# A change to a kernel

A Trainium2 kernel in raw Bass. Each change is traced through the code before it is run; then its result is given, and at the end why.

## The inputs

From the reference program:

~~~python
kernel_name = 'mk_decoder_preln_d1_seqx_r8_f8a738'
~~~

The reference program's inputs, by name, type and shape:

~~~text
x: float32 [16, 64, 256]
ctx_2048: float32 [16, 64, 256]
mask_BxS2_bk0: bool [16, 64]
L0_attn_Wq: float32 [256, 256]
L0_attn_bq: float32 [256]
L0_attn_Wk: float32 [256, 256]
L0_attn_bk: float32 [256]
L0_attn_Wv: float32 [256, 256]
L0_attn_bv: float32 [256]
L0_attn_Wo: float32 [256, 256]
L0_attn_bo: float32 [256]
L0_ffn_up_kernel: float32 [256, 1024]
L0_ffn_up_bias: float32 [1024]
L0_ffn_down_kernel: float32 [1024, 256]
L0_ffn_down_bias: float32 [256]
~~~

## The kernel

This version passes the check below. Parts that the changes do not touch are left out, as marked.

~~~python
from contextlib import ExitStack
import concourse.bass as bass
from concourse import mybir
F32 = mybir.dt.float32
F32R = mybir.dt.float32r
BF16 = mybir.dt.bfloat16
F16 = mybir.dt.float16
U32 = mybir.dt.uint32
U16 = mybir.dt.uint16
U8 = mybir.dt.uint8
ALU = mybir.AluOpType
ACT = mybir.ActivationFunctionType
AX_X = mybir.AxisListType.X
P = 128
B, S, E = 16, 64, 256
H = 16
D = E // H
F = 1024
TILES = B * S // P
HALF = TILES // 2
HT = HALF * P
EC = E // P
HC = P // D
UNITS = TILES * EC
FC = F // P
BLOCK = 32
KB = P // BLOCK
LN_EPS = 1e-5
ACT_SCALE = 1024.0
MASKED = -1e30
OTHER_ROW = -2e30
# ... lines 32 to 44 stand in the diff
        add("stats", (n, t), "dve", 0.9, before)
        add("rstd", (n, t), "pool", 0.5, [("stats", (n, t))])
        reused = [("turn", (n, t - len(ring)))] if t >= len(ring) else []
        add("norm", (n, t), "dve", 0.35, [("rstd", (n, t))] + reused)
        last = ("low", (t,)) if n == LN3 else ("turn_copy", (n, t))
        add("turn", (n, t), "pe", 0.45, [("norm", (n, t))], [ln_bank(n, t)], last)
# ... lines 51 to 56 stand in the diff
            layer_norm(LN1, t, [])
            add("add_bo", (t,), "pool", 0.65, [("norm", (LN1, t))])
# ... lines 59 to 67 stand in the diff
            add("v_own", (h, pair), "dve", 0.8, [("v_copy", (h, pair)), ("prepare", ())])
        add("v_move", (h,), "sp", 2.5, [("v_copy", (h, 1))] + ([("v_spread", (0,))] if h else []))
        add("v_spread", (h,), "act", 1.0, [("v_move", (h,)), ("prepare", ())])
    add("prepare", (), "pool", 9.0, [("rstd", (LN1, HALF - 1))])
    add("qk_bias", (), "dve", 0.4, [("stats", (LN1, 1))])
# ... lines 73 to 79 stand in the diff
        add("exp", (u,), "act", 0.55, [("centre", (u,))])
        add("sum", (u,), "dve", 0.95, [("exp", (u,))])
        add("normalise", (u,), "pool", 1.05, [("sum", (u,))])
# ... lines 83 to 92 left out
        reused = [("x_prob_T", (t - 2,))] if t >= 2 else [("x_table", ())]
# ... lines 94 to 103 left out
    for m in (UP, DOWN):
# ... lines 105 to 108 left out
        parts = 2 if m == UP else 1
        for j in range(parts):
            add("scale_T", (m, j), "pe", 0.45, [("binade", (m,))], [6], ("scale_copy", (m, j)))
            add("scale_copy", (m, j), "act", 0.5, [("scale_T", (m, j))])
        for s in range(4):
# ... lines 114 to 138 stand in the diff
    table = stages()
    names = {}
    for name, at in table:
# ... lines 142 to 146 left out
    for key, (_, _, after, _, _) in table.items():
# ... lines 148 to 156 left out
    ended, bank_reader, free_at = {}, {}, {}
    left = {key: len(after) for key, (_, _, after, _, _) in table.items()}
    ready = {key for key in table if not left[key]}
    order = []
    while ready:
# ... lines 162 to 168 stand in the diff
        engine = table[first][0]
        limit = starts[first] + patience
        key = max((k for k in starts if table[k][0] == engine and starts[k] <= limit), key=lambda k: way[k])
        _, us, _, banks, read_by = table[key]
# ... lines 173 to 185 left out
def decoder_layer(nc, x, ctx, ctx_by_feature, ctx_mask, Wq_T, bq, Wk_T, bk, Wv_T, bv, Wo_T, bo, W_up, W_up_T,
                  b_up, W_down, W_down_T, b_down, ident_heads, alibi, block_of_row, out):
    order = schedule()
    with ExitStack() as stack:
        def sb(name, shape, dt=F32):
            return stack.enter_context(nc.sbuf_tensor(name, shape, dt))
        def sem(name):
            return stack.enter_context(nc.semaphore(name))
        x_sb = sb("x_sb", [P, TILES, E])
# ... lines 195 to 204 left out
        b_up_sb = sb("b_up_sb", [P, FC])
        bo_all = sb("bo_all", [P, E])
        b_down_all = sb("b_down_all", [P, E])
        mask_u8 = sb("mask_u8", [P, TILES, S], U8)
        x_mask = sb("x_mask", [P, TILES, P], BF16)
        valid = sb("valid", [P, TILES])
        stats = sb("stats", [P, 3, TILES, 6])
        mean_var = sb("mean_var", [P, 3, TILES, 2])
        var_eps = sb("var_eps", [P, 3, TILES])
        rstd = sb("rstd", [P, 3, TILES])
        minus_half = sb("minus_half", [P, 1])
        xn = sb("xn", [P, 6, E])
        xn_T = sb("xn_T", [P, TILES, E])
# ... lines 218 to 224 stand in the diff
        rows_f = s_sb[0:BLOCK, 0:2, :].rearrange("p r n -> p (r n)")
        s_max = sb("s_max", [P, UNITS, HC])
        s_sum = sb("s_sum", [P, UNITS, HC])
# ... lines 228 to 237 left out
        raw = sb("raw", [P, 2 * F])
        amax = sb("amax", [P, 2, 64])
# ... lines 240 to 251 stand in the diff
        w_loaded = [sem(f"w_loaded{m}") for m in range(4)]
        bqk_loaded = sem("bqk_loaded")
        b_up_loaded = sem("b_up_loaded")
        rows_loaded = sem("rows_loaded")
        bias_loaded = sem("bias_loaded")
        mask_loaded = sem("mask_loaded")
        alibi_loaded = sem("alibi_loaded")
        ctx_loaded = sem("ctx_loaded")
        raw_loaded = sem("raw_loaded")
# ... lines 261 to 267 left out
        var_ready = [sem(f"var_ready{i}") for i in range(3)]
        rstd_ready = [sem(f"rstd_ready{i}") for i in range(3)]
        xn_ready = [sem(f"xn_ready{i}") for i in range(3)]
        xn_turned = [sem(f"xn_turned{i}") for i in range(3)]
        xn_copied = [sem(f"xn_copied{i}") for i in range(3)]
        xn_low_ready = sem("xn_low_ready")
# ... lines 274 to 279 stand in the diff
        scores_ready, scores_added = sem("scores_ready"), sem("scores_added")
        max_ready, centred = sem("max_ready"), sem("centred")
        exp_ready, inv_ready = sem("exp_ready"), sem("inv_ready")
        probs_ready = sem("probs_ready")
        probs_turned, probs_copied = sem("probs_turned"), sem("probs_copied")
        pv_ready, pv_copied = sem("pv_ready"), sem("pv_copied")
        bo_added, b_down_added = sem("bo_added"), sem("b_down_added")
        out_proj_ready, x1_ready = sem("out_proj_ready"), sem("x1_ready")
        x_scores_ready, x_scores_masked = sem("x_scores_ready"), sem("x_scores_masked")
        x_max_ready, x_exp_ready = sem("x_max_ready"), sem("x_exp_ready")
        x_probs_turned, x_probs_copied = sem("x_probs_turned"), sem("x_probs_copied")
        x_read_ready, x2_ready, x_scale_ready = sem("x_read_ready"), sem("x2_ready"), sem("x_scale_ready")
        amax_ready = sem("amax_ready")
        binade_ready = sem("binade_ready")
        scale_turned, scale_copied = sem("scale_turned"), sem("scale_copied")
        scale_spread, scale_ready = sem("scale_spread"), sem("scale_ready")
        quantised = sem("quantised")
# ... lines 297 to 303 stand in the diff
        raw_down = raw[:, :].rearrange("p (c n) -> p c n", c=FC)
        v2_rows = v2[:, :, :, :, :].rearrange("p (t b) g j d -> p t b g j d", b=2)
        block = stack.enter_context(nc.Block())
        def load_x_wait(eng, t):
            eng.wait_ge(x_loaded[min(t, HALF)], 16)
        def half_tokens(h, c):
            return xn_T[:, h * HALF:(h + 1) * HALF, c * P:(c + 1) * P]
        @block.sync
        def _(sp):
            for t in range(HALF):
# ... lines 314 to 326 stand in the diff
                    sp.wait_ge(v_copied, 2 * (h + 1))
                    if h == 1:
# ... lines 329 to 342 stand in the diff
                        sp.wait_ge(amax_ready, 8)
                        sp.dma_start(raw_down, W_down.rearrange("(c p) n -> p c n", p=P)).then_inc(raw_loaded, 16)
                if stage == "store":
                    t, = at
                    sp.wait_ge(final_ready, t + 1)
                    sp.dma_start(out_tiles[t], x_sb[:, t, :]).then_inc(stored, 16)
            sp.wait_ge(stored, 16 * TILES)
# ... lines 350 to 363 stand in the diff
                pool.wait_ge(rows_loaded, 16)
                pool.tensor_copy(rows[:, :], rows_f).then_inc(rows_ready, 1)
            def add_bo(t):
                pool.wait_ge(bias_loaded, 32)
# ... lines 368 to 377 stand in the diff
                    prepare()
                if stage == "add_bo":
                    add_bo(*at)
                if stage == "add_down":
                    t, = at
                    pool.wait_ge(xn_ready[LN3], t + 1)
                    pool.tensor_tensor(x_sb[:, t, :], x_sb[:, t, :], b_down_all[:, :], ALU.add).then_inc(
# ... lines 385 to 398 left out
        def _(act):
# ... lines 400 to 405 left out
            for stage, at in order:
                if stage == "turn_copy":
# ... lines 408 to 410 left out
                    if n == LN3:
                        act.activation(xn_T16[:, t, 0:E], b[:, 0:E], ACT.Copy, scale=ACT_SCALE).then_inc(
                            xn_copied[n], 1)
                    else:
                        act.activation(xn_T[:, t, :], b[:, 0:E], ACT.Copy).then_inc(xn_copied[n], 1)
                if stage == "q_copy":
                    h, c = at
                    act.wait_ge(qk_bias_ready, 2 + EC)
# ... lines 419 to 429 stand in the diff
                    last.then_inc(k2_ready[c], 1)
                if stage == "v_copy":
                    h, pair = at
# ... lines 433 to 442 stand in the diff
                    act.wait_ge(v2_zeroed, 1)
                    act.wait_ge(v_loaded[h], 32)
                    for b in range(2):
                        j = 1 - b
                        act.activation(v2_rows[j * S:(j + 1) * S, h * HALF:(h + 1) * HALF, b, :, j, :],
                                       v_moved[j * S:(j + 1) * S, :, :].rearrange("p t (g d) -> p t g d", d=D),
                                       ACT.Copy).then_inc(v2_moved, 1)
# ... lines 450 to 471 left out
                if stage == "x_prob_copy":
# ... lines 473 to 476 left out
                    act.activation(xp_T[:, t % 2, :], bank[6][:, 0:P], ACT.Copy).then_inc(x_probs_copied, 1)
                if stage == "scale_copy":
# ... lines 479 to 482 left out
                    act.activation(scale_T[0:n_blocks, first:first + width], bank[6][0:n_blocks, 0:width],
                                   ACT.Copy, scale=0.25).then_inc(scale_copied, 1)
# ... lines 485 to 502 stand in the diff
            def step(instruction):
                steps[0] += 1
                instruction.then_inc(dve_step, 1)
                dve.wait_ge(dve_step, steps[0])
            def qk_bias():
                dve.wait_ge(bqk_loaded, 48)
                dve.wait_ge(const_loaded, 16)
                dve.tensor_scalar(bq_scaled[:, :], bqkv[:, 0, :], D ** -0.5, None, ALU.mult).then_inc(qk_bias_ready, 1)
                for c in range(EC):
                    dve.tensor_scalar(bk_masked[:, c, :], head_mask, bqkv[:, 1, c:c + 1], None,
# ... lines 513 to 542 stand in the diff
                if stage == "stats":
# ... lines 544 to 546 left out
                    elif n == LN2:
                        dve.wait_ge(x1_ready, t + 1)
# ... lines 549 to 557 stand in the diff
                    ring = XN_RING[n]
                    if t >= len(ring):
                        dve.wait_ge(xn_turned[n], t - len(ring) + 1)
                    dve.tensor_scalar(xn[:, ring[t % len(ring)], :], x_sb[:, t, :], mean_var[:, n, t, 0:1],
                                      rstd[:, n, t:t + 1], ALU.subtract, ALU.mult).then_inc(xn_ready[n], 1)
                if stage == "low":
                    t, = at
                    dve.wait_ge(xn_copied[LN3], t + 1)
# ... lines 566 to 580 stand in the diff
                    dve.wait_ge(v_copied, 2 * h + pair + 1)
                    for b in range(2):
                        own = slice(b * S, (b + 1) * S)
                        t = h * HALF + 2 * pair
                        dst = v2_rows[own, t:t + 2, b, :, b, :]
                        dve.tensor_copy(dst, bank[v_bank(h, pair)][own, :].rearrange(
                            "p (t g j d) -> p t g j d", t=2, j=2, d=D)[:, :, :, b, :]).then_inc(v2_own, 1)
# ... lines 588 to 652 left out
                if stage == "binade":
                    m, = at
                    dve.wait_ge(amax_ready, 4 * m + 4)
                    step(dve.tensor_scalar(amax_floor[:, m, :], amax[:, m, :], 1e-30, None, ALU.max))
# ... lines 657 to 691 stand in the diff
                                            ident)
                    last.then_inc(xn_turned[n], 1)
                if stage in ("q", "k"):
                    h, c = at
                    m = WQ if stage == "q" else WK
# ... lines 697 to 705 stand in the diff
                    last.then_inc(q_ready if stage == "q" else k_ready, 1)
                if stage == "v":
# ... lines 708 to 714 stand in the diff
                                             xn_T[:, HALF * h + 2 * pair + j, i * P:(i + 1) * P], w_T[:, WV, i, :],
                                             start=(i == 0), stop=(i == EC - 1))
                    last.then_inc(v_ready, 1)
                if stage == "scores":
                    u, = at
# ... lines 720 to 727 stand in the diff
                                         k2[:, c, :, tok], start=True, stop=True)
                    last.then_inc(scores_ready, 1)
# ... lines 730 to 736 stand in the diff
                if stage == "pv":
                    u, = at
                    t, c = divmod(u, EC)
# ... lines 740 to 746 stand in the diff
                            last = pe.matmul(dst[g * 32:(g + 1) * 32, b * S:(b + 1) * S],
                                             v2[:, 2 * t + b, pair, :, :].rearrange("p j d -> p (j d)"),
                                             p_T[:, u % 2, g, b * S:(b + 1) * S], start=True, stop=True,
                                             skip_group_check=True)
                    last.then_inc(pv_ready, 1)
                if stage == "out_proj":
# ... lines 753 to 759 stand in the diff
                    last.then_inc(out_proj_ready, 1)
                if stage == "x_scores":
# ... lines 762 to 768 stand in the diff
                    last.then_inc(x_scores_ready, 1)
# ... lines 770 to 787 stand in the diff
                        last = pe.transpose(dst[0:n_blocks, i * P:(i + 1) * P],
                                            binade[:, m, n * n_blocks:(n + 1) * n_blocks], ident)
                    last.then_inc(scale_turned, 1)
                if stage == "spread":
# ... lines 792 to 798 stand in the diff
                                         scale_T[0:EC * KB, part * 512:(part + 1) * 512], start=True, stop=True)
                    else:
                        for i in range(2):
                            c = 2 * s + i
                            last = pe.matmul(dst[:, i * E:(i + 1) * E], rows[:, c * P:(c + 1) * P],
                                             scale_T[:, F:F + E], start=True, stop=True)
# ... lines 805 to 840 stand in the diff
    return 6
def qk_bank(kind, h, c):
    if h == 0:
        return (0 if kind == "q" else 2) + c
    return 5 if kind == "q" else 7
def v_bank(h, pair):
    return 5 if h == 1 or pair == 0 else 7
# ... lines 848 to 867 left out
    row = np.arange(P)
# ... lines 869 to 874 left out
    bias = -slopes[:, None, None] * np.abs(k - q).astype(np.float32)[None]
    bias = np.where(k > q, np.float32(MASKED), bias)
    alibi = np.ascontiguousarray(bias.transpose(1, 0, 2).reshape(S, H * S).astype(np.float32))
    weight_row = np.arange(FC * P)
    block_of_row = (weight_row[None, :] // BLOCK == np.arange(FC * KB)[:, None]).astype(np.float32)
# ... lines 880 to 895 left out
~~~

## The check

Each version is built for the chip and then run in the instruction-level simulator with its race detector on. The run must end, and the outputs must be finite and agree with the reference within bounds. A version can fail by a data race, a semaphore race, a deadlock, NaN or inf, wrong values, a read of memory that it has not written, or a refusal by the build. The simulator fills memory that was never written with NaN and refuses most reads of bytes that still belong to an earlier tile.

## Change 1, to the kernel above

~~~diff
--- before.py
+++ after.py
@@ -32,13 +32,18 @@
 ROUNDER = 96.0
 EXPONENT16 = 0x7F80
 S_RING = 5
-H_RING = 3
+GT = 2
+GROUPS = TILES // GT
+GN = GT * P
+GELU_RING = 4
+H_RING = 5
 LN1, LN2, LN3 = range(3)
 UP, DOWN = range(2)
 WQ, WK, WV, WO = range(4)
 def stages():
     table = {}
     def add(name, at, engine, us, after=(), banks=(), read_by=None):
+        read_by = [read_by] if isinstance(read_by, tuple) else list(read_by or [])
         table[(name, at)] = (engine, us, list(after), tuple(banks), read_by)
     def layer_norm(n, t, before):
         ring = XN_RING[n]
@@ -51,6 +56,7 @@
         add("turn_copy", (n, t), "act", 0.35, [("turn", (n, t))])
         if n == LN3:
             add("low", (t,), "dve", 0.4, [("turn_copy", (n, t))])
+    keys = {}
     for h in range(2):
         tiles = range(h * HALF, (h + 1) * HALF)
         for t in tiles:
@@ -59,9 +65,14 @@
         turned = [("turn_copy", (LN1, t)) for t in tiles]
         for c in range(EC):
             add("q", (h, c), "pe", 1.75, turned, [qk_bank("q", h, c)], ("q_copy", (h, c)))
-            add("q_copy", (h, c), "act", 0.6, [("q", (h, c))])
-            add("k", (h, c), "pe", 1.75, turned, [qk_bank("k", h, c)], ("k_copy", (h, c)))
-            add("k_copy", (h, c), K_ENGINE[h, c], 5.2, [("k", (h, c))])
+            add("q_copy", (h, c), "act", 0.6, [("q", (h, c)), ("qk_bias", ())])
+            copies = [("k_copy", (h, c))] * (K_HEADS[h, c] > 0) + [("k_rest", (h, c))] * (K_HEADS[h, c] < HC)
+            add("k", (h, c), "pe", 1.75, turned, [qk_bank("k", h, c)], copies)
+            if K_HEADS[h, c] > 0:
+                add("k_copy", (h, c), "act", 0.66 * K_HEADS[h, c], [("k", (h, c)), ("qk_bias", ())])
+            if K_HEADS[h, c] < HC:
+                add("k_rest", (h, c), "dve", 0.73 * (HC - K_HEADS[h, c]), [("k", (h, c)), ("qk_bias", ())])
+            keys[h, c] = copies
         for pair in range(2):
             add("v", (h, pair), "pe", 1.75, turned[:2 * pair + 2], [v_bank(h, pair)], ("v_own", (h, pair)))
             add("v_copy", (h, pair), "act", 0.8, [("v", (h, pair))] + ([("v_move", (0,))] if h else []))
@@ -73,7 +84,7 @@
     for u in range(UNITS):
         t, c = divmod(u, EC)
         h = t // HALF
-        add("scores", (u,), "pe", 1.75, [("q_copy", (h, c)), ("k_copy", (h, c))], [u % 2], ("add_max", (u,)))
+        add("scores", (u,), "pe", 1.75, [("q_copy", (h, c))] + keys[h, c], [u % 2], ("add_max", (u,)))
         reused = [("prob_T", (u - S_RING,))] if u >= S_RING else [("prepare", ())]
         add("add_max", (u,), "dve", 1.4, [("scores", (u,))] + reused)
         add("centre", (u,), "pool", 1.05, [("add_max", (u,))])
@@ -114,25 +125,28 @@
             i = 4 * m + s
             add("spread", (i,), "pe", 0.25, [("scale_copy", (m, parts - 1)), ("prepare", ())], [7],
                 ("spread_copy", (i,)))
-            add("spread_copy", (i,), "act", 0.5, [("spread", (i,))] + ([("quant", (i - 1,))] if i else []))
-            add("quant", (i,), "dve", 3.4, [("spread_copy", (i,)), ("reload", (2 * m,)), ("q", (1, 1)), ("k", (1, 1))])
+            reused = [("quant", (i // 2 - 2,))] if i >= 4 else []
+            add("spread_copy", (i,), "act", 0.5, [("spread", (i,))] + reused)
+        for s in range(2):
+            j = 2 * m + s
+            add("quant", (j,), "dve", 4.8, [("spread_copy", (2 * j + 1,)), ("reload", (2 * m,)), ("q", (1, 1)), ("k", (1, 1))])
     add("reload", (0,), "sp", 5.0, [("amax", (UP, 3))])
-    add("reload", (1,), "sp", 5.0, [("quant", (3,))])
+    add("reload", (1,), "sp", 5.0, [("quant", (1,))])
     add("reload", (2,), "sp", 5.0, [("amax", (DOWN, 3))])
-    for h in range(2):
+    for g in range(GROUPS):
+        tiles = range(g * GT, (g + 1) * GT)
         for f in range(FC):
-            i = FC * h + f
-            lows = [("low", (t,)) for t in range(h * HALF, (h + 1) * HALF)]
-            add("up", (i,), "pe", 0.9, lows + [("quant", (3,))], [i % 2], ("gelu", (i,)))
-            add("gelu", (i,), "act", 0.6, [("up", (i,))] + ([("split", (i - 2,))] if i >= 2 else []))
-            reused = [("down", (i - H_RING,))] if i >= H_RING else []
-            add("split", (i,), "dve", 1.1, [("gelu", (i,))] + reused)
-            free = []
-            if f == 0:
-                free = [("final", (HALF - 1,))] if h else [("prob_copy", (UNITS - 2,)), ("prob_copy", (UNITS - 1,))]
-            add("down", (i,), "pe", 0.9, [("split", (i,)), ("quant", (7,))] + free)
-        for t in range(h * HALF, (h + 1) * HALF):
-            add("final", (t,), "dve", 0.4, [("down", (FC * h + FC - 1,)), ("add_down", (t,))])
+            i = FC * g + f
+            lows = [("low", (t,)) for t in tiles]
+            add("up", (i,), "pe", 0.45, lows + [("quant", (1,))], [i % 2], ("gelu", (i,)))
+            reused = [("split", (i - GELU_RING,))] if i >= GELU_RING else []
+            reused += [("down", (i - H_RING,))] if i >= H_RING else []
+            add("gelu", (i,), "act", 0.75, [("up", (i,)), ("quant", (3,))] + reused)
+            add("split", (i,), "dve", 0.4, [("gelu", (i,))])
+            banks = [2 + g % 2] if f == 0 else []
+            add("down", (i,), "pe", 0.45, [("split", (i,))], banks, ("final", (tiles[-1],)))
+        for t in tiles:
+            add("final", (t,), "dve", 0.4, [("down", (FC * g + FC - 1,)), ("add_down", (t,))])
             add("store", (t,), "sp", 1.0, [("final", (t,))])
     return table
 def schedule(hop=0.15, patience=0.3):
@@ -162,7 +176,7 @@
         starts = {}
         for key in ready:
             engine, _, after, banks, _ = table[key]
-            readers = [bank_reader[b] for b in banks if b in bank_reader]
+            readers = [r for b in banks for r in bank_reader.get(b, [])]
             if all(r in ended for r in readers):
                 starts[key] = max([free_at.get(engine, 0.0)] + [ended[o] + hop for o in after + readers])
         first = min(starts, key=lambda k: (starts[k], -way[k]))
@@ -218,7 +232,7 @@
         xn_T16 = xn_T[:, :, :].bitcast(F16)
         q_T = sb("q_T", [P, EC, B * S])
         k2 = sb("k2", [P, EC, HC, B * S])
-        v_out = sb("v_out", [P, HALF, 2, P])
+        v_out = sb("v_out", [P, HALF, P])
         v_moved = sb("v_moved", [P, HALF, P])
         v2 = sb("v2", [P, B, H // 2, 2, D])
         s_sb = sb("s_sb", [P, S_RING, HC * S])
@@ -240,12 +254,14 @@
         amax_floor = sb("amax_floor", [P, 2, 64])
         binade = sb("binade", [P, 2, 64])
         scale_T = sb("scale_T", [BLOCK, F + E], BF16)
-        q_scale, q_code, q_x, q_big, q_sum = [sb(f"q_{n}", [P, 512], BF16) for n in ("scale", "code", "x", "big", "sum")]
         w_up_q = w_T[:, WQ:WK + 1, :, :].rearrange("p m c e -> p m (c e)").bitcast(BF16)
         w_down_q = sb("w_down_q", [P, FC, E], F32R)
-        h_sb = k2[:, 0, 0:2, 0:HT]
-        h_hi = sb("h_hi", [P, H_RING, HT], F32R)
-        h_lo = sb("h_lo", [P, H_RING, HT], F32R)
+        h_sb = sb("h_sb", [P, GELU_RING, GN])
+        h_hi = sb("h_hi", [P, H_RING, GN], F32R)
+        h_lo = sb("h_lo", [P, H_RING, GN], F32R)
+        q_scale = sb("q_scale", [P, 2, 1024], BF16)
+        q_big = sb("q_big", [P, 1024], BF16)
+        q_x, q_code = [h_sb[:, 2 * i:2 * i + 2, :].rearrange("p r n -> p (r n)").bitcast(BF16) for i in range(2)]
         bank = [stack.enter_context(nc.psum_tensor(f"bank{i}", [P, 512], F32)) for i in range(8)]
         x_loaded = [sem(f"x_loaded{i}") for i in range(HALF + 1)]
         const_loaded = sem("const_loaded")
@@ -274,6 +290,7 @@
         q_ready, q_copied = sem("q_ready"), sem("q_copied")
         k_ready = sem("k_ready")
         k2_ready = [sem(f"k2_ready{c}") for c in range(EC)]
+        k2_rest_ready = [sem(f"k2_rest_ready{c}") for c in range(EC)]
         v_ready, v_copied = sem("v_ready"), sem("v_copied")
         v_loaded = [sem(f"v_loaded{h}") for h in range(2)]
         v2_own, v2_moved = sem("v2_own"), sem("v2_moved")
@@ -297,7 +314,7 @@
         up_ready, gelu_ready = sem("up_ready"), sem("gelu_ready")
         split_ready, down_ready = sem("split_ready"), sem("down_ready")
         final_ready, stored = sem("final_ready"), sem("stored")
-        dve_step = sem("dve_step")
+        dve_step, pool_step = sem("dve_step"), sem("pool_step")
         x_tiles = x.rearrange("(t b) s e -> t (b s) e", b=2)
         out_tiles = out.rearrange("(t b) s e -> t (b s) e", b=2)
         raw_up = raw[:, :].rearrange("p (c n) -> p c n", c=EC)
@@ -314,13 +331,21 @@
                 sp.dma_start(x_sb[:, t, :], x_tiles[t]).then_inc(x_loaded[t], 16)
             sp.dma_start(x_sb[:, HALF:TILES, :], x_tiles[HALF:TILES].rearrange("t p e -> p t e")).then_inc(
                 x_loaded[HALF], 16)
+            sp.dma_start(raw[:, :].rearrange("p (c k) -> p c k", c=FC),
+                         W_up_T.rearrange("(c p) k -> p c k", p=P)).then_inc(raw_loaded, 16)
+            sp.dma_start(rows_f, block_of_row).then_inc(rows_loaded, 16)
             for b in range(2):
                 sp.dma_start(alibi_sb[b * S:(b + 1) * S, :, :], alibi.rearrange("q (c n) -> q c n", c=EC)).then_inc(
                     alibi_loaded, 16)
-            sp.dma_start(raw[:, :].rearrange("p (c k) -> p c k", c=FC),
-                         W_up_T.rearrange("(c p) k -> p c k", p=P)).then_inc(raw_loaded, 16)
+            for row, everywhere in ((bo, bo_all), (b_down, b_down_all)):
+                sp.dma_start(everywhere[:, :], row.unsqueeze(0).broadcast_to([P, E])).then_inc(bias_loaded, 16)
+            for b in range(2):
+                sp.dma_start(mask_u8[b * S:(b + 1) * S, :, :],
+                             ctx_mask.rearrange("(t b) s -> b t s", b=2)[b].unsqueeze(0).broadcast_to([S, TILES, S])
+                             ).then_inc(mask_loaded, 16)
             sp.dma_start(ctx_T[:, :, :, :], ctx_by_feature).then_inc(ctx_loaded, 16)
             sp.dma_start(ctx_sb[:, :, :], ctx.rearrange("(t b) s e -> (b s) t e", b=2)).then_inc(ctx_loaded, 16)
+            sp.dma_start(b_up_sb[:, :], b_up).then_inc(b_up_loaded, 16)
             for stage, at in order:
                 if stage == "v_move":
                     h = at[0]
@@ -329,14 +354,14 @@
                         sp.wait_ge(v2_moved, 2)
                     for b in range(2):
                         sp.dma_start(v_moved[(1 - b) * S:(2 - b) * S, :, :],
-                                     v_out[b * S:(b + 1) * S, :, 1 - b, :]).then_inc(v_loaded[h], 16)
+                                     v_out[b * S:(b + 1) * S, :, :]).then_inc(v_loaded[h], 16)
                 if stage == "reload":
                     n, = at
                     if n == 0:
                         sp.wait_ge(amax_ready, 4)
                         sp.dma_start(raw_up, W_up.rearrange("(c p) n -> p c n", p=P)).then_inc(raw_loaded, 16)
                     if n == 1:
-                        sp.wait_ge(quantised, 4)
+                        sp.wait_ge(quantised, 2)
                         sp.dma_start(raw[:, :].rearrange("p (c k) -> p c k", c=EC),
                                      W_down_T.rearrange("(c p) k -> p c k", p=P)).then_inc(raw_loaded, 16)
                     if n == 2:
@@ -350,14 +375,6 @@
         @block.gpsimd
         def _(pool):
             pool.memset(minus_half[:, :], -0.5).then_inc(half_set, 1)
-            for b in range(2):
-                pool.dma_start(mask_u8[b * S:(b + 1) * S, :, :],
-                               ctx_mask.rearrange("(t b) s -> b t s", b=2)[b].unsqueeze(0).broadcast_to([S, TILES, S])
-                               ).then_inc(mask_loaded, 16)
-            for row, everywhere in ((bo, bo_all), (b_down, b_down_all)):
-                pool.dma_start(everywhere[:, :], row.unsqueeze(0).broadcast_to([P, E])).then_inc(bias_loaded, 16)
-            pool.dma_start(b_up_sb[:, :], b_up).then_inc(b_up_loaded, 16)
-            pool.dma_start(rows_f, block_of_row).then_inc(rows_loaded, 16)
             def prepare():
                 pool.memset(v2[:, :, :, :, :], 0.0).then_inc(v2_zeroed, 1)
                 pool.memset(x_mask[:, :, :], OTHER_ROW).then_inc(x_mask_filled, 1)
@@ -368,10 +385,15 @@
                 pool.wait_ge(xn_ready[LN1], t + 1)
                 pool.tensor_tensor(x_sb[:, t, :], x_sb[:, t, :], bo_all[:, :], ALU.add).then_inc(bo_added, 1)
             pool.wait_ge(half_set, 1)
+            steps = 0
             for stage, at in order:
                 if stage == "rstd":
                     n, t = at
                     pool.wait_ge(var_ready[n], t + 1)
+                    pool.tensor_scalar(var_eps[:, n, t:t + 1], mean_var[:, n, t, 1:2], LN_EPS, None,
+                                       ALU.add).then_inc(pool_step, 1)
+                    steps += 1
+                    pool.wait_ge(pool_step, steps)
                     pool.tensor_tensor(rstd[:, n, t:t + 1], var_eps[:, n, t:t + 1], minus_half[:, :],
                                        ALU.pow).then_inc(rstd_ready[n], 1)
                 if stage == "prepare":
@@ -419,11 +441,11 @@
                     act.wait_ge(q_ready, EC * h + c + 1)
                     act.activation(q_T[:, c, h * HT:(h + 1) * HT], bank[qk_bank("q", h, c)][:, :], ACT.Identity,
                                    bias=bq_scaled[:, c:c + 1], scale=D ** -0.5).then_inc(q_copied, 1)
-                if stage == "k_copy" and K_ENGINE[at] == "act":
+                if stage == "k_copy":
                     h, c = at
                     act.wait_ge(qk_bias_ready, 2 + EC)
                     act.wait_ge(k_ready, EC * h + c + 1)
-                    for head in range(HC):
+                    for head in range(K_HEADS[at]):
                         last = act.activation(k2[:, c, head, h * HT:(h + 1) * HT], bank[qk_bank("k", h, c)][:, :],
                                               ACT.Identity, bias=bk_masked[:, c, head:head + 1],
                                               scale=head_mask[:, head:head + 1])
@@ -433,10 +455,11 @@
                     act.wait_ge(v_ready, 2 * h + pair + 1)
                     if h == 1 and pair == 0:
                         act.wait_ge(v_loaded[0], 32)
-                    for i in range(2):
-                        last = act.activation(v_out[:, 2 * pair + i, :, :].rearrange("p j (g d) -> p g j d", d=D),
-                                              bank[v_bank(h, pair)][:, i * E:(i + 1) * E].rearrange(
-                                                  "p (g j d) -> p g j d", j=2, d=D), ACT.Copy)
+                    for b in range(2):
+                        last = act.activation(
+                            v_out[b * S:(b + 1) * S, 2 * pair:2 * pair + 2, :].rearrange("p t (g d) -> p t g d", d=D),
+                            bank[v_bank(h, pair)][b * S:(b + 1) * S, :].rearrange(
+                                "p (t g j d) -> p t g j d", t=2, j=2, d=D)[:, :, :, 1 - b, :], ACT.Copy)
                     last.then_inc(v_copied, 1)
                 if stage == "v_spread":
                     h, = at
@@ -485,18 +508,23 @@
                 if stage == "spread_copy":
                     i, = at
                     act.wait_ge(scale_spread, i + 1)
-                    if i >= 1:
-                        act.wait_ge(quantised, i)
-                    act.activation(q_scale[:, :], bank[7][:, :], ACT.Copy).then_inc(scale_ready, 1)
+                    if i >= 4:
+                        act.wait_ge(quantised, i // 2 - 1)
+                    act.activation(q_scale[:, i // 2 % 2, i % 2 * 512:(i % 2 + 1) * 512], bank[7][:, :],
+                                   ACT.Copy).then_inc(scale_ready, 1)
                 if stage == "gelu":
                     i, = at
                     f = i % FC
                     act.wait_ge(b_up_loaded, 16)
                     act.wait_ge(up_ready, i + 1)
-                    if i >= 2:
-                        act.wait_ge(split_ready, i - 1)
-                    act.activation(h_sb[:, i % 2, :], bank[i % 2][:, :], ACT.Gelu_apprx_tanh,
-                                   bias=b_up_sb[:, f:f + 1], scale=1.0 / ACT_SCALE).then_inc(gelu_ready, 1)
+                    act.wait_ge(quantised, 4)
+                    if i >= H_RING:
+                        act.wait_ge(down_ready, i - H_RING + 1)
+                    if i >= GELU_RING:
+                        act.wait_ge(split_ready, i - GELU_RING + 1)
+                    for dst in (h_hi[:, i % H_RING, :], h_sb[:, i % GELU_RING, :]):
+                        act.activation(dst, bank[i % 2][:, 0:GN], ACT.Gelu_apprx_tanh, bias=b_up_sb[:, f:f + 1],
+                                       scale=1.0 / ACT_SCALE).then_inc(gelu_ready, 1)
         @block.vector
         def _(dve):
             steps = [0]
@@ -513,30 +541,45 @@
                                       ALU.mult).then_inc(qk_bias_ready, 1)
                 dve.memset(valid[:, :], 0.0).then_inc(qk_bias_ready, 1)
             def quantise(m, s):
-                lo = 512 * s
+                def turn(instruction):
+                    steps[0] += 1
+                    instruction.then_inc(dve_step, 1)
+                    dve.wait_ge(dve_step, steps[0] - 1)
+                parts = [slice(0, 512), slice(512, 1024)]
+                scale = q_scale[:, s, :]
+                words = raw[:, 1024 * s:1024 * (s + 1)].bitcast(U16).rearrange("p (n w) -> p n w", w=2)
                 dve.wait_ge(raw_loaded, 16 * (2 * m + 2))
-                words = raw[:, lo:lo + 512].bitcast(U16).rearrange("p (n w) -> p n w", w=2)
-                dve.tensor_scalar(q_x[:, :].bitcast(U16), words[:, :, 1], 0xFFFE, 1, ALU.bitwise_and, ALU.bitwise_or)
-                dve.wait_ge(scale_ready, 4 * m + s + 1)
-                step(dve.tensor_scalar(q_code[:, :].bitcast(U16), q_scale[:, :].bitcast(U16), -1.0,
-                                       float(254 << 7), ALU.mult, ALU.add))
-                step(dve.tensor_tensor(q_x[:, :], q_x[:, :], q_code[:, :], ALU.mult))
-                step(dve.tensor_scalar(q_code[:, :].bitcast(U16), q_x[:, :].bitcast(U16), EXPONENT16, None,
-                                       ALU.bitwise_and))
-                step(dve.tensor_scalar(q_big[:, :], q_code[:, :], 1.0, ROUNDER, ALU.max, ALU.mult))
-                step(dve.tensor_tensor(q_sum[:, :], q_x[:, :], q_big[:, :], ALU.add))
-                step(dve.tensor_tensor(q_code[:, :], q_sum[:, :], q_big[:, :], ALU.subtract))
-                step(dve.tensor_scalar(q_sum[:, :], q_code[:, :], 6.0, -6.0, ALU.min, ALU.max))
+                dve.wait_ge(dve_step, steps[0])
+                if m or s:
+                    dve.wait_ge(quantised, 2 * m + s)
+                for n in parts:
+                    turn(dve.tensor_scalar(q_x[:, n].bitcast(U16), words[:, n, 1], 0xFFFE, 1, ALU.bitwise_and,
+                                           ALU.bitwise_or))
+                dve.wait_ge(scale_ready, 4 * m + 2 * s + 2)
+                for n in parts:
+                    turn(dve.tensor_scalar(q_code[:, n].bitcast(U16), scale[:, n].bitcast(U16), -1.0,
+                                           float(254 << 7), ALU.mult, ALU.add))
+                for n in parts:
+                    turn(dve.tensor_tensor(q_x[:, n], q_x[:, n], q_code[:, n], ALU.mult))
+                for n in parts:
+                    turn(dve.tensor_scalar(q_code[:, n].bitcast(U16), q_x[:, n].bitcast(U16), EXPONENT16, None,
+                                           ALU.bitwise_and))
+                for n in parts:
+                    turn(dve.tensor_scalar(q_big[:, n], q_code[:, n], 1.0, ROUNDER, ALU.max, ALU.mult))
+                for n in parts:
+                    turn(dve.tensor_tensor(q_x[:, n], q_x[:, n], q_big[:, n], ALU.add))
+                for n in parts:
+                    turn(dve.tensor_tensor(q_code[:, n], q_x[:, n], q_big[:, n], ALU.subtract))
+                for n in parts:
+                    turn(dve.tensor_scalar(q_x[:, n], q_code[:, n], 6.0, -6.0, ALU.min, ALU.max))
+                dve.wait_ge(dve_step, steps[0])
                 if m == UP:
                     dve.wait_ge(q_ready, 2 * EC)
                     dve.wait_ge(k_ready, 2 * EC)
-                    dve.tensor_tensor(w_up_q[:, s // 2, (s % 2) * 512:(s % 2 + 1) * 512], q_sum[:, :], q_scale[:, :],
-                                      ALU.mult).then_inc(quantised, 1)
+                    dve.tensor_tensor(w_up_q[:, s, :], q_x[:, :], scale, ALU.mult).then_inc(quantised, 1)
                 else:
-                    dve.tensor_tensor(w_down_q[:, 2 * s:2 * s + 2, :],
-                                      q_sum[:, :].rearrange("p (c n) -> p c n", c=2),
-                                      q_scale[:, :].rearrange("p (c n) -> p c n", c=2),
-                                      ALU.mult).then_inc(quantised, 1)
+                    dve.tensor_tensor(w_down_q[:, 4 * s:4 * s + 4, :], q_x[:, :].rearrange("p (c n) -> p c n", c=4),
+                                      scale.rearrange("p (c n) -> p c n", c=4), ALU.mult).then_inc(quantised, 1)
             for stage, at in order:
                 if stage == "qk_bias":
                     qk_bias()
@@ -549,9 +592,7 @@
                     else:
                         dve.wait_ge(x2_ready, t + 1)
                     step(dve.bn_stats(stats[:, n, t, :], x_sb[:, t, :]))
-                    step(dve.bn_aggr(mean_var[:, n, t, :], stats[:, n, t, :]))
-                    dve.tensor_scalar(var_eps[:, n, t:t + 1], mean_var[:, n, t, 1:2], LN_EPS, None,
-                                      ALU.add).then_inc(var_ready[n], 1)
+                    dve.bn_aggr(mean_var[:, n, t, :], stats[:, n, t, :]).then_inc(var_ready[n], 1)
                 if stage == "norm":
                     n, t = at
                     dve.wait_ge(rstd_ready[n], t + 1)
@@ -566,15 +607,15 @@
                     dve.scalar_tensor_tensor(out=xn_T16[:, t, E:2 * E], in0=bank[ln_bank(LN3, t)][:, 0:E],
                                              scalar=ACT_SCALE, in1=xn_T16[:, t, 0:E], op0=ALU.mult,
                                              op1=ALU.subtract).then_inc(xn_low_ready, 1)
-                if stage == "k_copy" and K_ENGINE[at] == "dve":
+                if stage == "k_rest":
                     h, c = at
                     dve.wait_ge(qk_bias_ready, 2 + EC)
                     dve.wait_ge(k_ready, EC * h + c + 1)
-                    for head in range(HC):
+                    for head in range(K_HEADS[at], HC):
                         last = dve.tensor_scalar(k2[:, c, head, h * HT:(h + 1) * HT], bank[qk_bank("k", h, c)][:, :],
                                                  head_mask[:, head:head + 1], bk_masked[:, c, head:head + 1],
                                                  ALU.mult, ALU.add)
-                    last.then_inc(k2_ready[c], 1)
+                    last.then_inc(k2_rest_ready[c], 1)
                 if stage == "v_own":
                     h, pair = at
                     dve.wait_ge(v2_zeroed, 1)
@@ -657,35 +698,37 @@
                     dve.tensor_scalar(binade[:, m, :].bitcast(U32), amax_floor[:, m, :].bitcast(U32),
                                       0x7F800000, None, ALU.bitwise_and).then_inc(binade_ready, 1)
                 if stage == "quant":
-                    quantise(*divmod(at[0], 4))
+                    quantise(*divmod(at[0], 2))
                 if stage == "split":
                     i, = at
-                    dve.wait_ge(gelu_ready, i + 1)
-                    if i >= H_RING:
-                        dve.wait_ge(down_ready, i - H_RING + 1)
-                    hi, lo = h_hi[:, i % H_RING, :], h_lo[:, i % H_RING, :]
-                    step(dve.tensor_copy(hi, h_sb[:, i % 2, :]))
-                    dve.tensor_tensor(lo, h_sb[:, i % 2, :], hi.bitcast(F32), ALU.subtract).then_inc(split_ready, 1)
+                    dve.wait_ge(gelu_ready, 2 * i + 2)
+                    dve.tensor_tensor(h_lo[:, i % H_RING, :], h_sb[:, i % GELU_RING, :],
+                                      h_hi[:, i % H_RING, :].bitcast(F32), ALU.subtract).then_inc(split_ready, 1)
                 if stage == "final":
                     t, = at
-                    dve.wait_ge(down_ready, FC * (t // HALF + 1))
+                    g = t // GT
+                    dve.wait_ge(down_ready, FC * (g + 1))
                     dve.wait_ge(b_down_added, t + 1)
-                    dve.tensor_tensor(x_sb[:, t, :], bank[2 + t % HALF // 2][:, (t % 2) * E:(t % 2 + 1) * E],
+                    dve.tensor_tensor(x_sb[:, t, :], bank[2 + g % 2][:, (t % GT) * E:(t % GT + 1) * E],
                                       x_sb[:, t, :], ALU.add).then_inc(final_ready, 1)
         @block.tensor
         def _(pe):
             read_by = {}
-            def claim(b, reader_done, value):
-                if b in read_by:
-                    pe.wait_ge(*read_by[b])
-                read_by[b] = (reader_done, value)
+            def claim(b, *readers_done):
+                for reader_done, value in read_by.get(b, ()):
+                    pe.wait_ge(reader_done, value)
+                read_by[b] = readers_done
                 return bank[b]
+            def keys_copied(h, c):
+                mine = [(k2_ready[c], sum(K_HEADS[i, c] > 0 for i in range(h + 1)))] if K_HEADS[h, c] > 0 else []
+                rest = sum(K_HEADS[i, c] < HC for i in range(h + 1))
+                return mine + ([(k2_rest_ready[c], rest)] if K_HEADS[h, c] < HC else [])
             pe.wait_ge(const_loaded, 16)
             for stage, at in order:
                 if stage == "turn":
                     n, t = at
                     pe.wait_ge(xn_ready[n], t + 1)
-                    dst = claim(ln_bank(n, t), *((xn_low_ready if n == LN3 else xn_copied[n]), t + 1))
+                    dst = claim(ln_bank(n, t), ((xn_low_ready if n == LN3 else xn_copied[n]), t + 1))
                     ring = XN_RING[n]
                     for c in range(EC):
                         last = pe.transpose(dst[:, c * P:(c + 1) * P], xn[:, ring[t % len(ring)], c * P:(c + 1) * P],
@@ -697,9 +740,9 @@
                     pe.wait_ge(w_loaded[m], 16)
                     pe.wait_ge(xn_copied[LN1], HALF * (h + 1))
                     if stage == "q":
-                        dst = claim(qk_bank("q", h, c), q_copied, EC * h + c + 1)
+                        dst = claim(qk_bank("q", h, c), (q_copied, EC * h + c + 1))
                     else:
-                        dst = claim(qk_bank("k", h, c), k2_ready[c], h + 1)
+                        dst = claim(qk_bank("k", h, c), *keys_copied(h, c))
                     for i in range(EC):
                         last = pe.matmul(dst[:, :], w_T[:, m, i, c * P:(c + 1) * P], half_tokens(h, i),
                                          start=(i == 0), stop=(i == EC - 1))
@@ -708,7 +751,7 @@
                     h, pair = at
                     pe.wait_ge(w_loaded[WV], 16)
                     pe.wait_ge(xn_copied[LN1], HALF * h + 2 * pair + 2)
-                    dst = claim(v_bank(h, pair), v2_own, 2 * (2 * h + pair + 1))
+                    dst = claim(v_bank(h, pair), (v2_own, 2 * (2 * h + pair + 1)))
                     for j in range(2):
                         for i in range(EC):
                             last = pe.matmul(dst[:, j * E:(j + 1) * E],
@@ -720,8 +763,9 @@
                     t, c = divmod(u, EC)
                     h = t // HALF
                     pe.wait_ge(q_copied, EC * h + c + 1)
-                    pe.wait_ge(k2_ready[c], h + 1)
-                    dst = claim(u % 2, scores_added, u + 1)
+                    for copied, value in keys_copied(h, c):
+                        pe.wait_ge(copied, value)
+                    dst = claim(u % 2, (scores_added, u + 1))
                     for b in range(2):
                         tok = slice(t * P + b * S, t * P + (b + 1) * S)
                         last = pe.matmul(dst[b * S:(b + 1) * S, :].rearrange("p (h k) -> p h k", h=HC), q_T[:, c, tok],
@@ -730,7 +774,7 @@
                 if stage == "prob_T":
                     u, = at
                     pe.wait_ge(probs_ready, u + 1)
-                    dst = claim(2 + u % 2, probs_copied, u + 1)
+                    dst = claim(2 + u % 2, (probs_copied, u + 1))
                     for g in range(4):
                         last = pe.transpose(dst[:, g * P:(g + 1) * P], s_sb[:, u % S_RING, g * P:(g + 1) * P], ident)
                     last.then_inc(probs_turned, 1)
@@ -740,7 +784,7 @@
                     pe.wait_ge(v2_own, 4 * (t // HALF + 1))
                     pe.wait_ge(v2_moved, 2 * (t // HALF + 1))
                     pe.wait_ge(probs_copied, u + 1)
-                    dst = claim(4, pv_copied, u + 1)
+                    dst = claim(4, (pv_copied, u + 1))
                     for b in range(2):
                         for g in range(4):
                             pair = c * 4 + g
@@ -753,7 +797,7 @@
                     t, = at
                     pe.wait_ge(w_loaded[WO], 16)
                     pe.wait_ge(pv_copied, EC * (t + 1))
-                    dst = claim(5, x1_ready, t + 1)
+                    dst = claim(5, (x1_ready, t + 1))
                     for c in range(EC):
                         last = pe.matmul(dst[:, 0:E], attn_T[:, c, t * P:(t + 1) * P], w_T[:, WO, c, :],
                                          start=(c == 0), stop=(c == EC - 1))
@@ -762,7 +806,7 @@
                     t, = at
                     pe.wait_ge(xn_copied[LN2], t + 1)
                     pe.wait_ge(ctx_loaded, 32)
-                    dst = claim(7, x_scores_masked, t + 1)
+                    dst = claim(7, (x_scores_masked, t + 1))
                     for c in range(EC):
                         last = pe.matmul(dst[:, 0:P], xn_T[:, t, c * P:(c + 1) * P], ctx_T[:, t, c, :],
                                          start=(c == 0), stop=(c == EC - 1))
@@ -770,18 +814,18 @@
                 if stage == "x_prob_T":
                     t, = at
                     pe.wait_ge(x_exp_ready, t + 1)
-                    dst = claim(6, x_probs_copied, t + 1)
+                    dst = claim(6, (x_probs_copied, t + 1))
                     pe.transpose(dst[:, 0:P], xs_sb[:, t % 2, :], ident).then_inc(x_probs_turned, 1)
                 if stage == "x_read":
                     t, = at
                     pe.wait_ge(x_probs_copied, t + 1)
-                    dst = claim(5, x2_ready, t + 1)
+                    dst = claim(5, (x2_ready, t + 1))
                     pe.matmul(dst[:, 0:E], xp_T[:, t % 2, :], ctx_sb[:, t, :], start=True, stop=True).then_inc(
                         x_read_ready, 1)
                 if stage == "scale_T":
                     m, j = at
                     pe.wait_ge(binade_ready, m + 1)
-                    dst = claim(6, scale_copied, 2 * m + j + 1)
+                    dst = claim(6, (scale_copied, 2 * m + j + 1))
                     n_blocks, count = (EC * KB, 4) if m == UP else (FC * KB, 2)
                     for i in range(count):
                         n = 4 * j + i
@@ -792,7 +836,7 @@
                     m, s = divmod(at[0], 4)
                     pe.wait_ge(rows_ready, 1)
                     pe.wait_ge(scale_copied, 3 if m == DOWN else 2)
-                    dst = claim(7, scale_ready, 4 * m + s + 1)
+                    dst = claim(7, (scale_ready, 4 * m + s + 1))
                     if m == UP:
                         c, part = divmod(s, 2)
                         last = pe.matmul(dst[:, :], rows[0:EC * KB, c * P:(c + 1) * P],
@@ -805,36 +849,35 @@
                     last.then_inc(scale_spread, 1)
                 if stage == "up":
                     i, = at
-                    h, f = divmod(i, FC)
-                    pe.wait_ge(quantised, 4)
-                    pe.wait_ge(xn_low_ready, HALF * (h + 1))
-                    dst = claim(i % 2, gelu_ready, i + 1)
+                    g, f = divmod(i, FC)
+                    pe.wait_ge(quantised, 2)
+                    pe.wait_ge(xn_low_ready, GT * (g + 1))
+                    dst = claim(i % 2, (gelu_ready, 2 * i + 2))
                     k = 0
                     for c in range(EC):
                         for part in range(2):
                             at16 = part * E + c * P
-                            last = pe.matmul(dst[:, :], w_up_q[:, c, f * P:(f + 1) * P],
-                                             xn_T16[:, h * HALF:(h + 1) * HALF, at16:at16 + P],
+                            last = pe.matmul(dst[:, 0:GN], w_up_q[:, c, f * P:(f + 1) * P],
+                                             xn_T16[:, g * GT:(g + 1) * GT, at16:at16 + P],
                                              start=(k == 0), stop=(k == 3))
                             k += 1
                     last.then_inc(up_ready, 1)
                 if stage == "down":
                     i, = at
-                    h, f = divmod(i, FC)
-                    pe.wait_ge(quantised, 8)
+                    g, f = divmod(i, FC)
+                    pe.wait_ge(quantised, 4)
                     pe.wait_ge(split_ready, i + 1)
                     if f == 0:
-                        for b in range(2):
-                            claim(2 + b, final_ready, HALF * h + 2 * b + 2)
-                    for t in range(HALF):
-                        dst = bank[2 + t // 2][:, (t % 2) * E:(t % 2 + 1) * E]
+                        claim(2 + g % 2, (final_ready, GT * (g + 1)))
+                    for t in range(GT):
+                        dst = bank[2 + g % 2][:, t * E:(t + 1) * E]
                         for part, src in enumerate((h_hi, h_lo)):
                             last = pe.matmul(dst, src[:, i % H_RING, t * P:(t + 1) * P], w_down_q[:, f, :],
-                                             start=(f == 0 and part == 0 and t % 2 == 0),
+                                             start=(f == 0 and part == 0 and t == 0),
                                              stop=(f == FC - 1 and part == 1), skip_group_check=True)
                     last.then_inc(down_ready, 1)
 XN_RING = {LN1: (0, 1), LN2: (2, 3), LN3: (4, 5)}
-K_ENGINE = {(0, 0): "act", (0, 1): "dve", (1, 0): "act", (1, 1): "act"}
+K_HEADS = {(0, 0): 4, (0, 1): 5, (1, 0): 8, (1, 1): 8}
 def ln_bank(n, t):
     if n == LN1:
         return t if t < HALF else 6
~~~

### Trace

1. Hunks in order.
- Constants: GT=2, GROUPS, GN=256, GELU_RING=4, H_RING 3→5. `read_by` becomes a list of keys.
- Stage table: `k_copy` splits into `k_copy` (act) and `k_rest` (dve). Eight `quant` stages become four. MLP runs by groups of two tiles, down banks `2 + g % 2`.
- `v_out` loses its j axis.
- The five q_ tiles go. `q_scale` has two slots, `q_big` one; `q_x`/`q_code` alias a new `h_sb`. `h_hi`/`h_lo` are five slots of 256.
- Semaphores `k2_rest_ready[c]` and `pool_step` are added.
- Mask, bias, b_up and rows loads move from pool to sp; `reload` 1 waits `quantised` 2.
- `var_eps` moves from dve to pool.
- Act: partial k copy, v_copy by batch half, spread_copy ring, gelu written twice.
- Dve: quantise pipelined on halves, split and final retimed.
- PE: claims take several readers; up/down by group.

2. Do the moved loads keep their waits? `rows_loaded` 16, `bias_loaded` 32 from two DMAs and `mask_loaded` 32 from two are the same totals. Casting DMAs would be illegal on sp; the Trainium skill ties casts to GpSimd. `block_of_row` is float32 into F32 `rows_f`, 32 × 1024. The dtype of `ctx_mask` is in left-out lines; the tile name `mask_u8` gives no sign of a cast. Nothing printed fails here.

3. rstd: `bn_aggr(...).then_inc(var_ready[n], 1)` follows a stepped bn_stats. Pool waits `var_ready` t+1, writes `var_eps`, increments `pool_step`, waits that count, then runs pow. The norm's read of `mean_var` follows `rstd_ready`, hence bn_aggr. The removed step is replaced by the pool wait.

4. v_copy: for b=0, source rows 0..63 viewed (t=2, g=8, j=2, d=16), j=1, gives [64,2,8,16]; destination `v_out[0:64, 2*pair:2*pair+2, :]` has the same shape. v_move sends those rows to 64..127, as before. The second activation increments, and ScalarE is strict FIFO. Reuse at h=1 waits `v_loaded[0]` 32. `v_own` waits `v_copied`, so dve reads the bank after both act reads.

5. Key split. K_HEADS is 4, 5, 8, 8. For (0,0) act writes heads 0..3 and increments `k2_ready[0]`; dve writes 4..7 and increments `k2_rest_ready[0]`. `keys_copied(0,0)` is (k2_ready,1),(k2_rest,1); `keys_copied(1,0)` is (k2_ready,2) only, matching two act copies and no rest at h=1. Scores and the next claim of banks 2 and 3 wait on both. Data dependencies hold.

6. Does the split collide in PSUM? Act and dve both read bank 2 (then 3) across 128 partitions after the same `k_ready`, and nothing orders them against each other. The Trainium skill says on silicon ScalarE-read with VectorE-read of one bank and quadrant raises PSUM_COLLISION. Both accesses only read, so no value depends on their order; whether the simulator's detector counts a pair of reads is not shown by the code. This stays the one open risk.

7. quantise: `turn` issues N and waits for N−1. Issue order is x0, x1, c0, c1, m0, m1, and so on. Before m0 the count covers c0; before m1, m0 is issued and c1 done. Each later half reads what the same half wrote two instructions earlier: and0 after m0, big0 after and0, the add after big0, the subtract, the clamp. In-place `q_x` + `q_big` is elementwise over identical addresses. A full `dve_step` wait precedes the product. The next call waits `quantised` 2m+s, so the product has finished reading `q_x`.

8. Sizes: two h_sb slots are 512 fp32, hence 1024 bf16, matching q_x. `words` is 1024 fp32, viewed 1024×2 U16. UP: s is row chunk c, and `w_up_q[:, s, :]` is 1024 bf16. Spread i=4m+2c+part lands in slot `i // 2 % 2` = c, columns part·512. DOWN: s=1 writes chunks 4..7 from spreads 6 and 7. All agree.

9. Ring of q_scale: spread_copy 4 and 5 wait `quantised` 1, 6 and 7 wait 2; slot 0 was read by quant 0, slot 1 by quant 1. quant waits `scale_ready` 4m+2s+2: 2, 4, 6, 8. Reload 1 waits both UP products, hence both reads of raw; `raw_loaded` thresholds 32 and 64 match the first, second and fourth loads.

10. gelu: the aliased h_sb is free after `act.wait_ge(quantised, 4)`. i=0: hi slot 0, h slot 0, gelu_ready 2. i=4: split_ready 1 frees h slot 0. i=5: down_ready 1 frees hi slot 0. Last, i=31: down_ready 27, split_ready 28, gelu_ready 64. h_lo slot i%5 is free because split waits `gelu_ready` 2i+2, which follows the down wait. up i+2 claims its bank at 2i+2, after both activations. The hi write to an F32R tile rounds on ScalarE as the dve copy did; the residual is taken against the stored hi.

11. Could gelu's wait for four quants jam act? gelu depends on `quant` (3) in the table, so in a dependency-respecting order all spread_copies come first; up 2 waits for gelu 0 through its bank. How same-named stages are kept in order is in left-out lines; the diff leaves those unchanged.

12. down: group g uses bank 2+g%2, two tiles × 256 = 512 columns. `start` only at f=0, part 0, t=0: it clears the bank's bits, and tile 1's first write then overwrites. Groups 0 and 1 use different banks; group 2 claims bank 2 at final_ready 2. final waits down_ready 8(g+1). The earlier prob_copy readers are waited by the claim.

13. Space per partition: removed 5120 (q_) + 2048 (v_out) + 2048 (h_hi/h_lo); added 4096 + 4096 + 2048. Net +1024 bytes, small.

14. Weighing: semaphore counts, rings and shapes close. The riskiest aliasing, q_x/q_code inside h_sb, is closed by `act.wait_ge(quantised, 4)`. The remaining doubt is the unordered act and dve reads of banks 2 and 3; since neither writes, the outputs do not change, and a report there would be a bank conflict. The forecast is a pass, with that bank conflict as the main alternative.

Verdict before the run: it passes the check (chance of passing: 62 in 100).

### Result

The version failed with a data race.

~~~text
PsumBankConflict: PSUM bank conflict (core 0): Activation READ(bank2) and the earlier DVE READ(bank2) both use PSUM bank 2, partitions 0-31, and nothing orders them: the earlier instruction is DVE instruction #34 and engine Activation is only synchronized with DVE instructions through #30.
Prior Instruction I-886 : DVE TensorScalarPtr out=[dt.float32@k2_set+7168:[[16384, 128], [1, 512]]] in=[dt.float32@bank2_set:[[512, 128], [1, 512]], dt.float32@const_set+135:[[136, 128], [1, 1]], dt.float32@bk_masked_set+7:[[16, 128], [1, 1]]] op0=AluOpType.mult reverse0=False op1=AluOpType.add reverse1=False apply_transpose=False is_tensor_scalar_addr=False is_scalar_tensor_tensor=False is_tensor_tensor_scan=False negate_second_output=False  update:S[k2_rest_ready0]++1
Current Instruction I-329 : ACT Activation wait:S[k_ready]>=1 out=[dt.float32@k2_set:[[16384, 128], [1, 512]]] in=[dt.float32@bank2_set:[[512, 128], [1, 512]], dt.float32@bk_masked_set:[[16, 128], [1, 1]], dt.float32@const_set+128:[[136, 128], [1, 1]], 0] func=ActivationFunctionType.Identity 
~~~

## Trying a fix

Step 6 found it: I-886 is `k_rest` head 7 (`k2_set+7168`), DVE #34, and I-329 is `k_copy` head 0, which waits only `k_ready` 1 and knows DVE through #30. Bank 3 has the same gap; one wait in `k_copy` orders both.

~~~diff
--- before.py
+++ after.py
@@ -70,5 +70,5 @@
             add("k", (h, c), "pe", 1.75, turned, [qk_bank("k", h, c)], copies)
             if K_HEADS[h, c] > 0:
-                add("k_copy", (h, c), "act", 0.66 * K_HEADS[h, c], [("k", (h, c)), ("qk_bias", ())])
+                add("k_copy", (h, c), "act", 0.66 * K_HEADS[h, c], [("k", (h, c)), ("qk_bias", ())] + copies[1:])
             if K_HEADS[h, c] < HC:
                 add("k_rest", (h, c), "dve", 0.73 * (HC - K_HEADS[h, c]), [("k", (h, c)), ("qk_bias", ())])
@@ -446,4 +446,6 @@
                     act.wait_ge(qk_bias_ready, 2 + EC)
                     act.wait_ge(k_ready, EC * h + c + 1)
+                    if K_HEADS[at] < HC:
+                        act.wait_ge(k2_rest_ready[c], sum(K_HEADS[i, c] < HC for i in range(h + 1)))
                     for head in range(K_HEADS[at]):
                         last = act.activation(k2[:, c, head, h * HT:(h + 1) * HT], bank[qk_bank("k", h, c)][:, :],
~~~

ScalarE now reads banks 2 and 3 only after `k2_rest_ready[c]` reaches 1, which follows the last VectorE read. `copies[1:]` adds `k_rest` to the table's dependencies, so the engine orders should contain no cycle; at h=1 the list is empty and no wait is added. No space changes. The risk left is a fault in the later, unexercised stages, or a schedule upset in left-out lines; a pass is more likely. Chance of passing: 78 in 100.

The patched version passed the check.

The run confirms the added order under the check, not on a chip, where the patched version was not run. The patch cures the fault and gives up the overlap of the two key shares of one bank; neither hunk was tested alone. "waits only `k_ready` 1" omits `qk_bias_ready`. "reads banks 2 and 3 only after" and "the last VectorE read" hold for the h=0 key copies alone: `turn_copy` of LN1 reads these banks earlier, and `final` reads them on VectorE later.

## Why change 1 failed

The deciding rule is in the Trainium skill's PSUM page: two engines may not use one bank and quadrant at once, reads included. Before the change `K_ENGINE` gave each key block to a single engine, so its reads of the bank stood in one queue.

A chip would meet this fault where the two reads overlap: that page reports `PSUM_COLLISION` and wrong data (this kernel was not run there).

The trace in hindsight. Step 6 found the exact pair and the right rule and kept it as an open risk, but discounted it: "Both accesses only read, so no value depends on their order". That assumed an ordinary memory race. The page behind the rule says colliding readers mostly get wrong data, so values do depend on whether the reads are kept apart, and the result classes this bank conflict as a data race. The printed lines sufficed: `K_HEADS` of 4 and 5 at h=0, two consumers waiting on the same `k_ready`, one bank.

Step 14 repeated the error with "since neither writes, the outputs do not change", and so ranked the failure as a mere alternative.

Step 4 is sound for its own pair, because `v_own` waits for `v_copied` before VectorE reads the bank; the same question asked of the keys had no such line until the patched version.

Step 9 has a slip without effect: the thresholds 32 and 64 match the second and fourth loads of `raw`, not the first as well.

Step 13's net of +1024 bytes recounts correctly.

To carry over. When a change splits the reading of one PSUM bank and quadrant between ScalarE and VectorE, look for a wait that orders the two readers; waiting on the same matmul is not enough, since two reads of one bank and quadrant by different engines also conflict when nothing orders them.
